# A change to a kernel

A Trainium2 kernel in raw Bass. Each change is traced through the code before it is run; then its result is given, and at the end why.

## The inputs

From the reference program:

~~~python
kernel_name = 'mk_early_fusion_embed_d1_tok_img768_r4_2b1ecd'
~~~

The reference program's inputs, by name, type and shape:

~~~text
x: float32 [64, 3, 224, 224]
x_txt: int32 [64, 32]
L0_tok_ln_gamma: float32 [3840]
L0_tok_ln_beta: float32 [3840]
L0_tok_W: float32 [3840, 192]
L0_tok_b: float32 [192]
L0_txt_tok_table: float32 [50257, 192]
L0_txt_pos_table: float32 [16, 192]
L0_txt_carry_W: float32 [192, 192]
L0_attn_Wqkv_w: float32 [576, 192]
L0_attn_Wqkv_b: float32 [576]
L0_attn_Wproj_w: float32 [192, 192]
L0_attn_Wproj_b: float32 [192]
L0_ffn_w1: float32 [768, 192]
L0_ffn_g1: float32 [192]
L0_ffn_w2: float32 [192, 768]
L0_ffn_g2: float32 [768]
~~~

## The kernel

This version passes the check below. Parts that the changes do not touch are left out, as marked.

~~~python
from contextlib import ExitStack
import concourse.bass as bass
from concourse import mybir
F32 = mybir.dt.float32
BF16 = mybir.dt.bfloat16
F16 = mybir.dt.float16
I32 = mybir.dt.int32
ALU = mybir.AluOpType
ACT = mybir.ActivationFunctionType
AX_X = mybir.AxisListType.X
IMAGES, CH, SIDE, PATCH = 64, 3, 224, 16
GRID = SIDE // PATCH
IMG_TOK, TXT_TOK, DIM = GRID * GRID, 32, 192
TOK = IMG_TOK + TXT_TOK
SHIFTS = 5
PATCH_DIM = PATCH * PATCH * SHIFTS * CH
HEADS, HD = 12, 16
HIDDEN = 4 * DIM
BASE = 16
ROWS_A = 8
TA = ROWS_A * GRID
TBI = IMG_TOK - TA
TB = TOK - TA
HALF = DIM // 2
GROUPS, PER = 3, 4
OFFS = PATCH // 2 + 1
LO, HI = CH * (PATCH + 2), 64 + CH * (PATCH + 2)
SK = TOK + TB
NCH = HIDDEN // 128
MAGIC16 = 1536.0
# ... lines 31 to 45 stand in the diff
    with ctx:
        def sb(name, shape, dt=F32):
            return ctx.enter_context(nc.sbuf_tensor(name, shape, dt))
        def sem(name):
            return ctx.enter_context(nc.semaphore(name))
# ... lines 51 to 59 left out
        ident = consts[:, 0:128]
        mult, mult_root = consts[:, 256:256 + OFFS], consts[:, 256 + OFFS:256 + MULT]
# ... lines 62 to 69 stand in the diff
        front_st = sb("front_st", [128, 16])
        ln_st = sb("ln_st", [128, 32])
        tok_t = sb("tok_t", [128, 2, DIM])
        xn = sb("xn", [128, 2, DIM])
        xnT = sb("xnT", [128, 2, TOK])
        wq_pad = sb("wq_pad", [128, 2, GROUPS, 128])
# ... lines 76 to 90 stand in the diff
        w2t = sb("w2t", [128, NCH, DIM], F16)
        isw = sb("isw", [128, 10])
        colsum = sb("colsum", [128, 3])
        idx = sb("idx", [128, IMAGES * TXT_TOK // 128], I32)
# ... lines 95 to 127 left out
        gel = part(probs_f, 0, 4 * HIDDEN).rearrange("p (b t d) -> p b t d", b=2, t=2)
# ... lines 129 to 131 left out
        q1 = part(xpix[0][:, :], 768, DIM).bitcast(F16).rearrange("p (t d) -> p t d", t=2)
        q1T = part(xpix[0][:, :], 960, 2 * TB).bitcast(F16).rearrange("p (t c k) -> p t c k", t=2, c=2)
        q2T = part(xpix[0][:, :], 1192, NCH * TB).bitcast(F16).rearrange("p (t c k) -> p t c k", t=2, c=NCH)
        v2 = part(xpix[1][:, :], 0, 4 * HIDDEN).rearrange("p (b t d) -> p b t d", b=2, t=2)
# ... lines 136 to 144 stand in the diff
        s_setw = sem("setup_weights_loaded")
        s_gam = sem("gamma_loaded")
# ... lines 147 to 166 left out
        s_statrd = sem("patch_stats_read")
        s_front = sem("patch_products_ready")
        s_tokrd = sem("patch_products_read")
# ... lines 170 to 176 left out
        s_xts = sem("normalised_transposed_copied")
        s_qp = sem("queries_ready")
        s_vp = sem("values_ready")
# ... lines 180 to 187 stand in the diff
        s_mt = sem("maxima_transposed")
        s_aux = sem("mask_and_maxima_copied")
        s_s2 = sem("scores_ready")
        s_p = sem("probabilities_ready")
        s_o = sem("attended_ready")
        s_oc = sem("attended_copied")
        s_at = sem("attended_normalised")
        s_z = sem("projection_ready")
        s_h2 = sem("attention_added")
# ... lines 197 to 205 left out
        f_v2 = sem("gelu_weighted")
# ... lines 207 to 212 left out
        f_vc = sem("vector_chain_ffn")
        s_apart = {eng: sem(f"waits_apart_{name}") for eng, name in ((nc.vector, "vector"), (nc.gpsimd, "pool"))}
# ... lines 215 to 227 stand in the diff
        def apart(eng):
            eng.sem_inc(s_apart[eng], 1)
# ... lines 230 to 232 left out
        def _(sp):
            sp.dma_start(consts[:, :], cf).then_inc(s_const, 16)
            sp.dma_start(cb_f, cb).then_inc(s_const, 16)
# ... lines 236 to 270 left out
            for c in range(2):
                rows = slice(c * HALF, (c + 1) * HALF)
                sp.dma_start(smallw[0:HALF, c, :], carry[rows, :]).then_inc(s_setw, 16)
                sp.dma_start(smallw[0:HALF, 2 + c, :], qkv_w[rows, :]).then_inc(s_setw, 16)
                sp.dma_start(smallw[0:HALF, 4 + c, :], proj_w[rows, :]).then_inc(s_setw, 16)
                sp.dma_start(w2n[0:HALF, c * HIDDEN:(c + 1) * HIDDEN], w2[rows, :]).then_inc(s_ffw, 16)
            sp.dma_start(rowb[0:1, 0:DIM], tok_b.rearrange("(a d) -> a d", a=1)).then_inc(s_setw, 16)
            sp.dma_start(posn[0:BASE, :], pos).then_inc(s_setw, 16)
            sp.dma_start(g1_b[:, :], g1.partition_broadcast(128)).then_inc(s_setw, 16)
            sp.dma_start(g2_b[:, :], g2.partition_broadcast(128)).then_inc(s_setw, 16)
            sp.wait_ge(s_zero, 5)
            sp.dma_start(bias_q[HALF:HALF + 1, :], qkv_b[0:DIM].rearrange("(a d) -> a d", a=1)).then_inc(s_setw, 16)
            for g in range(GROUPS):
                lo = PER * HD * g
                sp.dma_start(wq_pad[HALF:HALF + 1, 0, g, :].rearrange("p (j d) -> p j d", j=PER)[:, :, 0:HD],
                             qkv_b[lo:lo + PER * HD].rearrange("(a j d) -> a j d", a=1, j=PER)).then_inc(s_setw, 16)
# ... lines 287 to 290 left out
            def load_pixels(n, par):
                buf = xpix[par][:, :].rearrange("p (h w) -> p h w", h=GRID)
                rows = x[bass.ds(n, 1)].rearrange("a c (h i) w -> (a c) i h w", i=PATCH)
                for first, col in ((0, 0), (64, 1)):
                    for c in range(CH):
                        sp.dma_start(buf[first + PATCH * c:first + PATCH * (c + 1), :, 0:SIDE - col],
                                     rows[c][:, :, col:]).then_inc(s_x[par], 16)
                    sp.dma_start(buf[first + 48:first + 51, 1:GRID, 0:SIDE - col],
                                 rows[:, PATCH - 1, 0:GRID - 1, col:]).then_inc(s_x[par], 16)
                    sp.dma_start(buf[first + 51:first + 54, 0:GRID - 1, 0:SIDE - col],
                                 rows[:, 0, 1:GRID, col:]).then_inc(s_x[par], 16)
            sp.wait_ge(s_pad, 3)
            load_pixels(0, 0)
            sp.wait_ge(s_vset, V_SETUP)
            for k in range(4):
                dst = h_all[TBI:TB, :].rearrange("p (g k t d) -> p g k t d", k=4, t=2, d=DIM)[:, :, k, 1, :]
                sp.dma_start(dst, gath[32 * k:32 * k + 32, :, :]).then_inc(s_text, 16)
            sp.wait_ge(s_pad, 4)
            load_pixels(1, 1)
            def next_pixels(m, par):
# ... lines 311 to 330 stand in the diff
                    sp.dma_start(out[bass.ds(n, 1), lo:hi, :].rearrange("a t d -> (a t) d"),
                                 y[0:hi - lo, tile, :]).then_inc(f_out, 16)
            sp.wait_ge(f_out, 32 * IMAGES)
# ... lines 334 to 336 left out
        def _(pool):
# ... lines 338 to 346 left out
            def sides(m, par, count):
                pool.wait_ge(s_x[par], 16 * XDMA * count)
                edge = [t.rearrange("p (h w) -> p h w", h=GRID) for t in (side[par][:, :], xpix[par][:, :])]
                src = edge[1][:, :, PATCH - 1:SIDE - 1:PATCH]
                after(pool, s_lrstd, m)
                apart(pool)
                nc.gpsimd.tensor_copy(edge[0][0:LO, :, 1:GRID], src[0:LO]).then_inc(s_side, 1)
                pool.wait_ge(s_side, 2 * m + 1)
                apart(pool)
                nc.gpsimd.tensor_copy(edge[0][64:HI, :, 0:GRID - 1], src[64:HI]).then_inc(s_side, 1)
                pool.wait_ge(s_side, 2 * m + 2)
            def add_squares(m):
                pool.wait_ge(s_sq, m + 1)
                after(pool, s_stat, m)
                for k, (out_, a, b) in enumerate(((xsq[0:HI, 0:4, :], xsq[0:HI, 0:4, :], xsq[0:HI, 4:8, :]),
                                                  (xsq[0:HI, 0:2, :], xsq[0:HI, 0:2, :], xsq[0:HI, 2:4, :]),
                                                  (xsq[0:HI, 0, :], xsq[0:HI, 0, :], xsq[0:HI, 1, :]),
                                                  (ssq_sb[0:HI, :], xsq[0:HI, 0, :], xsq[0:HI, 8, :]))):
                    nc.gpsimd.tensor_tensor(out_, a, b, ALU.add).then_inc(s_ssq, 1)
                    pool.wait_ge(s_ssq, 4 * m + k + 1)
            def roots(m):
                pool.wait_ge(s_fvar, m + 1)
                nc.gpsimd.tensor_tensor(front_st[:, 8:10], front_st[:, 6:8], expo[:, 0:2],
                                        ALU.pow).then_inc(s_frstd, 1)
                pool.wait_ge(s_lvar, m + 1)
                nc.gpsimd.tensor_tensor(ln_st[:, 18:20], ln_st[:, 16:18], expo[:, 0:2],
                                        ALU.pow).then_inc(s_lrstd, 1)
            pool.wait_ge(s_pad, 3)
            pool.wait_ge(s_gath, 16 * N_G)
            sides(0, 0, 1)
            pool.wait_ge(s_tset, T_SETUP)
# ... lines 378 to 395 stand in the diff
                    nc.gpsimd.tensor_tensor(ff_st[:, b, 20:24], ff_st[:, b, 16:20], expo[:, 0:4],
                                            ALU.pow).then_inc(f_r1, 1)
                if not (isinstance(i, int) and (i < 0 or i >= IMAGES)):
                    after(pool, f_q2, i - 1)
                    for tile, P in enumerate((TA, TB)):
                        pool.wait_ge(f_g, 2 * i + tile + 1)
                        if tile == 0:
# ... lines 403 to 410 stand in the diff
            ffn_step(1, 1)
            ffn_step(2, 0)
            ffn_step(3, 1)
            with pool.Fori(2, PAIRS - 1) as t:
# ... lines 415 to 420 left out
        def _(dve):
            V = nc.vector
            steps = [0]
            def step(ins):
                steps[0] += 1
                ins.then_inc(s_vset, 1)
                dve.wait_ge(s_vset, steps[0])
# ... lines 428 to 434 left out
            step(V.memset(gel_sum[:, :, :], 1.0))
            step(V.memset(xnT[HALF:HALF + 1, :, :], 1.0))
# ... lines 437 to 442 stand in the diff
            step(V.tensor_copy(ident_h[:, :], ident))
            step(V.tensor_copy(w_eff[:, :, DIM:DIM + 1], mult.unsqueeze(2)))
# ... lines 445 to 532 left out
            links = [0, None]
            def link(ins):
                links[0] += 1
                ins.then_inc(s_vc, 1)
                dve.wait_ge(s_vc, links[1] + links[0])
            def front(m, between=None):
# ... lines 539 to 545 left out
                last.then_inc(s_statrd, 1)
                dve.wait_ge(s_statrd, m + 1)
# ... lines 548 to 553 left out
                last.then_inc(s_tokrd, 1)
                dve.wait_ge(s_tokrd, m + 1)
# ... lines 556 to 568 left out
                V.tensor_scalar(ln_st[:, 16:18], ln_st[:, 13:16:2], EPS_LN, None, ALU.add).then_inc(s_lvar, 1)
# ... lines 570 to 572 left out
                after(dve, s_xt, m)
                for tile, P in enumerate((TA, TB)):
                    last = V.tensor_scalar(xn[0:P, tile, :], h_all[0:P, hcols(m, tile)],
                                           ln_st[0:P, 12 + 2 * tile:13 + 2 * tile],
# ... lines 577 to 638 stand in the diff
                flinks[0] += 1
                ins.then_inc(f_vc, 1)
                dve.wait_ge(f_vc, flinks[1] + flinks[0])
            def ffn_step(i, b, new=True, mid=True, last_=True, skipped=0):
# ... lines 643 to 673 left out
                if last_:
# ... lines 675 to 677 left out
                    for tile, P in enumerate((TA, TB)):
                        end = V.scalar_tensor_tensor(y[0:P, tile, :], ps[0:P, 1, tile * 256:tile * 256 + DIM],
# ... lines 680 to 687 left out
                if new or mid:
# ... lines 689 to 694 left out
                    V.scalar_tensor_tensor(st[:, 36:40], st[:, 32:36], 127.0, st[:, 20:24],
                                           ALU.mult, ALU.mult).then_inc(f_sc, 1)
# ... lines 697 to 704 left out
            dve.wait_ge(s_h2, IMAGES)
# ... lines 706 to 719 left out
        def _(act):
            A = nc.scalar.activation
            def edge_squares(m, par, count):
                act.wait_ge(s_x[par], 16 * XDMA * count)
                after(act, s_ssq, 4 * m)
                act.wait_ge(s_side, 2 * (m + 1))
                pixels = xpix[par][0:HI, :].rearrange("p (t m e) -> p e m t", m=8, e=2)[:, 0]
                for o in (0, 7):
                    A(xsq[0:HI, o, :], pixels[:, o, :], ACT.Square, scale=mult_root[0:HI, o:o + 1])
                A(xsq[0:HI, 8, :], side[par][0:HI, :], ACT.Square, scale=mult_root[0:HI, 8:9])
# ... lines 730 to 783 stand in the diff
                act.wait_ge(s_wsrc[s], 16 * W_LOADS[s])
                for j in range(PATCH):
                    last = A(wraw[s][0:CH * PATCH, j, :], wraw[s][0:CH * PATCH, j, :], ACT.Copy,
# ... lines 787 to 790 left out
            spare = ps[:, 1:4, :].rearrange("p b k -> p (b k)")
            A(spare[:, 0:NCH * DIM], w1n, ACT.Abs, accum_out=colsum[:, 0:1]).then_inc(s_abs, 1)
            act.wait_ge(s_abs, 1)
            A(spare[0:HALF, 0:2 * HIDDEN], w2n[0:HALF], ACT.Abs, accum_out=colsum[0:HALF, 1:2]).then_inc(s_abs, 1)
# ... lines 795 to 809 stand in the diff
                    act.wait_ge(f_sc, i + 2)
                    after(act, f_t2, i - 1)
                ins = A(q2[0:P, tile, :], v2[0:P, 1 - b, tile, :], ACT.Copy, bias=MAGIC16,
# ... lines 813 to 815 left out
            def ffn_step(i, b, new=True, mid=True):
                m, j = i + 1, i - 1
                if new:
                    act.wait_ge(f_t1, m + 1)
                    after(act, f_m1, 2 * m)
                    for tile, P in enumerate((TA, TB)):
                        src = bank16(0, 4 * TB, F16).rearrange("p (t c k) -> p t c k", t=2, c=2)
# ... lines 823 to 834 left out
                if mid:
                    act.wait_ge(f_t2, j + 1)
                    after(act, f_m2, j)
                    for tile, P in enumerate((TA, TB)):
                        src = bank16(6 + tile, NCH * TB, F16).rearrange("p (c k) -> p c k", c=NCH)
# ... lines 840 to 847 left out
            act.wait_ge(s_h2, IMAGES)
# ... lines 849 to 860 left out
        def _(pe):
            MM, TR = nc.tensor.matmul, nc.tensor.transpose
            def patches(m, par, count, first, end):
                if first == 0:
                    pe.wait_ge(s_x[par], 16 * XDMA * count)
                    pe.wait_ge(s_side, 2 * (m + 1))
                    after(pe, s_tokrd, m)
                for i in range(first, end):
                    tile, o = i // OFFS, i % OFFS
                    lo, P = ((0, TA), (TA, TBI))[tile]
                    if o < 8:
                        src = xpix[par][0:HI, :].rearrange("p (t k) -> p t k", k=PATCH)[:, lo:lo + P, 2 * o]
                    else:
                        src = side[par][0:HI, lo:lo + P]
                    last = MM(ps_tok[tile][0:P, :], src, w_eff[0:HI, o, :], start=(o == 0), stop=(o == OFFS - 1))
                if end == 2 * OFFS:
                    last.then_inc(s_front, 1)
# ... lines 878 to 890 left out
            for g in range(GROUPS):
                for r in range(2):
                    lo = (g % 2) * DIM + r * HALF
# ... lines 894 to 897 left out
            pe.wait_ge(s_vset, READY2)
            for c in range(2):
                dst = bank16(6 + c, HIDDEN, F16)
# ... lines 901 to 904 left out
            pe.wait_ge(s_vset, READY2 + 8)
            for k in range(NCH):
                dst = bank16(6 + k // 3, 3 * DIM, F16)
                for r in range(2):
                    lo = (k % 3) * DIM + r * HALF
# ... lines 910 to 912 left out
            pe.wait_ge(s_vset, READY2 + 1)
# ... lines 914 to 916 left out
            pe.wait_ge(s_vset, READY2 + 6)
            for c in range(2):
                MM(ps[:, 4, 0:DIM], posTr[0:HALF, c, :], carryT[0:HALF, c, :], start=(c == 0), stop=False)
            MM(ps[:, 4, 0:DIM], rev, posn[0:BASE, :], start=False, stop=True).then_inc(s_tset, 1)
            pe.wait_ge(s_vset, READY2 + 12)
            MM(ps[:, 5, 0:DIM], ones[0:1, :], rowb[0:1, 0:DIM], start=True, stop=True).then_inc(s_tset, 1)
            pe.wait_ge(s_vset, V_SETUP)
            def square_turn(m):
                pe.wait_ge(s_ssq, 4 * (m + 1))
                for tile, (lo, P) in enumerate(((0, TA), (TA, TBI))):
                    last = MM(ps_stat[0:P, tile:tile + 1], ssq_sb[0:HI, lo:lo + P], ones[0:HI, 0:1],
                              start=True, stop=True)
# ... lines 929 to 1013 stand in the diff
            def project(n):
# ... lines 1015 to 1076 stand in the diff
                dst = bank16(0, 4 * TB, F16).rearrange("p (t c k) -> p t c k", t=2, c=2)
                for tile, P in enumerate((TA, TB)):
                    for c in range(2):
                        last = TR(dst[0:HALF, tile, c, 0:P], q1[0:P, tile, c * HALF:(c + 1) * HALF],
# ... lines 1081 to 1093 left out
            def turn_second(n):
                pe.wait_ge(f_q2, n + 1)
                after(pe, f_t2s, n)
                for tile, P in enumerate((TA, TB)):
                    dst = bank16(6 + tile, NCH * TB, F16).rearrange("p (c k) -> p c k", c=NCH)
# ... lines 1099 to 1118 left out
            pe.wait_ge(s_h2, IMAGES)
# ... lines 1120 to 1131 left out
def shape_constants():
# ... lines 1133 to 1138 left out
    count = np.zeros((LO, 18), np.float32)
# ... lines 1140 to 1146 left out
    mult = np.zeros((128, OFFS), np.float32)
    mult[0:LO, 0:8] = count[:, 1:17:2]
    mult[64:HI, 0:8] = count[:, 2:17:2]
    mult[0:LO, 8], mult[64:HI, 8] = count[:, 0], count[:, 17]
    assert (mult[:, 1:7] == mult[:, 1:2]).all()
    cf[:, 256:256 + MULT] = np.concatenate([mult, np.sqrt(mult)], axis=1)
# ... lines 1153 to 1167 stand in the diff
        'L0_attn_Wproj_b', 'L0_ffn_w1', 'L0_ffn_g1', 'L0_ffn_w2', 'L0_ffn_g2']
def kernel(**inputs):
    import numpy as np
# ... lines 1171 to 1180 left out
        args.append(nc.dram_tensor(name, a.shape, F32, kind="ExternalInput").ap())
# ... lines 1182 to 1185 left out
~~~

## The check

Each version is built for the chip and then run in the instruction-level simulator with its race detector on. The run must end, and the outputs must be finite and agree with the reference within bounds. A version can fail by a data race, a semaphore race, a deadlock, NaN or inf, wrong values, a read of memory that it has not written, or a refusal by the build. The simulator fills memory that was never written with NaN and refuses most reads of bytes that still belong to an earlier tile.

## Change 1, to the kernel above

~~~diff
--- before.py
+++ after.py
@@ -31,15 +31,17 @@
 MAGIC32 = 12582912.0
 NEG = -4.0e10
 EPS_LN, EPS_RMS = 1e-5, 1e-6
-READY1, READY2 = 35, 51
+READY1, READY2 = 36, 52
 N_W = HIDDEN * DIM
 MULT = 2 * OFFS
 C_F32 = 128 + 128 + MULT + 128 + 1
-STEP = 2
-STEPS = HEADS // STEP
+PAIR = 2
+STEPS = HEADS // PAIR
 Q_SPAN = 32768.0
-C_AUX = HEADS * TB
-C_MASK = C_AUX + 3 * 128
+C_SEL = GROUPS * TB
+C_MASK = C_SEL + TB
+DENS = GROUPS * TOK
+SPREAD = 18
 def build(nc, x, x_txt, gamma, beta, tok_w, tok_b, table, pos, carry, qkv_w, qkv_b,
           proj_w, proj_b, w1, g1, w2, g2, cf, cb, out):
     ctx = ExitStack()
@@ -62,8 +64,9 @@
         rev = consts[0:BASE, 256 + MULT:384 + MULT]
         low_rows = consts[:, 384 + MULT:C_F32]
         maskc = sb("maskc", [128, C_MASK], BF16)
-        aux_w = maskc[:, 0:C_AUX].rearrange("p (h k) -> p h k", h=HEADS)
-        mrows = maskc[:, C_AUX:C_MASK].rearrange("p (t k) -> p t k", t=3)
+        sel = maskc[:, 0:C_SEL].rearrange("p (g k) -> p g k", g=GROUPS)
+        tri = maskc[:, C_SEL:C_MASK]
+        nmax = sb("nmax", [128, 2, 128], BF16)
         ident_b = sb("ident_b", [128, 128], BF16)
         ident_h = sb("ident_h", [128, 128], F16)
         ones = sb("ones", [128, 128])
@@ -76,15 +79,18 @@
         bias_q = sb("bias_q", [128, DIM])
         fold = sb("fold", [128, PER * HD], F16)
         wp_pad = sb("wp_pad", [128, GROUPS, DIM])
-        q_hi = sb("q_hi", [128, GROUPS, TOK], F16)
-        q_lo = sb("q_lo", [128, GROUPS, TOK], F16)
-        q_mix = sb("q_mix", [128, GROUPS, TOK], F16)
+        q_hi = [sb(f"q_hi{i}", [128, GROUPS, TOK], F16) for i in range(2)]
+        q_lo = [sb(f"q_lo{i}", [128, GROUPS, TOK], F16) for i in range(2)]
+        q_mix = [sb(f"q_mix{i}", [128, GROUPS, TOK], F16) for i in range(2)]
         vaug = sb("vaug", [128, 2, HEADS, 32])
         aux = sb("aux", [128, SK], BF16)
         probs = sb("probs", [128, GROUPS, PER, SK])
         o_sb = sb("o_sb", [128, GROUPS, TOK])
         rden = sb("rden", [128, GROUPS, TOK])
         aT = sb("aT", [128, GROUPS, TOK])
+        den = sb("den", [PER * SPREAD, DENS // SPREAD])
+        den_inv = sb("den_inv", [PER * SPREAD, DENS // SPREAD])
+        den_rows = nc.dram_tensor("den_rows", (PER * SPREAD, DENS // SPREAD), F32, kind="Internal").ap()
         g1_b = sb("g1_b", [128, DIM])
         g2_b = sb("g2_b", [128, HIDDEN])
         w1t = sb("w1t", [128, 2, HIDDEN], F16)
@@ -136,9 +142,9 @@
         gsq = xsq[:, :, :].rearrange("p o t -> p (o t)")[:, 0:2 * HIDDEN].rearrange("p (t d) -> p t d", t=2)
         ps = ctx.enter_context(nc.psum_tensor("ps", [128, 8, 512], F32))
         ps_tok = [ps[:, 0, 0:DIM + 1], ps[:, 0, 256:256 + DIM + 1]]
-        ps_stat = ps[:, 1, IMG_TOK:IMG_TOK + 2]
-        ps_q = ps[:, 4:6, :].rearrange("p b (s k) -> p (b s) k", s=2)[:, 0:GROUPS, 0:TOK]
-        ps_o = [ps[:, 3, 0:TOK], ps[:, 0, 0:TOK], ps[:, 1, 256:256 + TOK]]
+        ps_stat = ps[:, 0, 200:202]
+        ps_q = ps[:, 2:4, :].rearrange("p b (s k) -> p (b s) k", s=2)[:, 0:GROUPS, 0:TOK]
+        ps_o = ps_q
         def bank16(b, n, dt):
             return ps[:, b, 0:n // 2].bitcast(dt)
         s_const = sem("constants_loaded")
@@ -180,8 +186,10 @@
         s_q = sem("queries_high_ready")
         s_mix = sem("queries_mixed")
         s_lo = sem("queries_low_ready")
+        s_den = sem("denominators_spread")
         s_rc = sem("denominators_inverted")
-        s_sh = sem("denominators_moved")
+        s_row = sem("inverses_stored")
+        s_sh = sem("inverses_broadcast")
         s_v = sem("values_copied")
         s_s1 = sem("max_scores_ready")
         s_mx = sem("maxima_ready")
@@ -215,13 +223,13 @@
         block = ctx.enter_context(nc.Block())
         PAIRS = IMAGES // 2
         XDMA = 10
-        S1R = 6
-        MXK = S1R + 1
+        MXR = 3
+        OCS = 2
         V_FRONT = 5
         COLSUM = 11
-        V_SETUP, T_SETUP = 68, 9
+        V_SETUP, T_SETUP = 69, 9
         W_LOADS = [3, 3, 3, 6, 6]
-        S1_ROUNDS = [(0, 2, 0, 3), (0, 0, 0, 3), (1, 2, 0, 2), (1, 0, 0, 2), (1, 2, 2, 3), (1, 0, 2, 3)]
+        S1_ROUNDS = [(0, 0, 3), (1, 0, 2), (1, 2, 3)]
         def after(eng, s, value):
             if not (isinstance(value, int) and value <= 0):
                 eng.wait_ge(s, value)
@@ -311,20 +319,37 @@
                 sp.wait_ge(s_front, m + 1)
                 sp.wait_ge(s_sq, m + 1)
                 load_pixels(m + 2, par)
-            def move_inverses(n):
-                for k, groups in enumerate((slice(0, 2), slice(2, 3))):
-                    sp.wait_ge(s_rc, GROUPS * n + k + 2)
-                    for j in range(PER):
-                        sp.dma_start(rden[32 * j:32 * j + HD, groups, :],
-                                     rden[32 * j + HD:32 * j + 2 * HD, groups, :]).then_inc(s_sh, 16)
+            def turn_denominators(n):
+                sp.wait_ge(s_oc, OCS * (n + 1))
+                for j in range(PER):
+                    row = 32 * j + HD
+                    sp.dma_start(den[SPREAD * j:SPREAD * (j + 1), :],
+                                 o_sb[row:row + 1, :, :].rearrange("p g k -> p (g k)")
+                                 .rearrange("p (s k) -> p s k", s=SPREAD)).then_inc(s_den, 16)
+                sp.wait_ge(s_rc, n + 1)
+                sp.dma_start(den_rows, den_inv[:, :]).then_inc(s_row, 16)
+                sp.wait_ge(s_row, 16 * (n + 1))
+                after(sp, s_at, n)
+                for j in range(PER):
+                    src = den_rows[SPREAD * j:SPREAD * (j + 1), :].rearrange("s k -> (s k)")
+                    sp.dma_start(rden[32 * j:32 * j + 32, :, :].rearrange("p g k -> p (g k)"),
+                                 src.partition_broadcast(32)).then_inc(s_sh, 16)
             next_pixels(0, 0)
             next_pixels(1, 1)
-            with sp.Fori(0, PAIRS - 2) as t:
+            next_pixels(2, 0)
+            def step_images(n, par, old=True, load=True):
+                if old:
+                    turn_denominators(n)
+                if load:
+                    next_pixels(n + 3, par)
+            step_images(0, 1)
+            step_images(1, 0)
+            with sp.Fori(1, PAIRS - 3) as t:
                 for par in range(2):
-                    move_inverses(2 * t + par)
-                    next_pixels(2 * t + par + 2, par)
-            for n in range(IMAGES - 4, IMAGES):
-                move_inverses(n)
+                    step_images(2 * t + par, 1 - par)
+            step_images(IMAGES - 6, 1)
+            for n in range(IMAGES - 5, IMAGES):
+                step_images(n, None, load=False)
             with sp.Fori(0, IMAGES) as n:
                 sp.wait_ge(f_y, n + 1)
                 for tile, (lo, hi) in enumerate(((0, TA), (TA, TOK))):
@@ -378,18 +403,21 @@
             nc.gpsimd.memset(xpix[1][:, :], 0.0).then_inc(s_pad, 1)
             pool.wait_ge(s_pad, 4)
             add_squares(0)
-            roots(0)
-            sides(1, 1, 1)
-            add_squares(1)
-            def pair(t):
+            def step_images(n, par, count, newer=True, newest=True):
+                if newer:
+                    roots(n + 2)
+                if newest:
+                    sides(n + 3, par, count)
+                    add_squares(n + 3)
+            step_images(-2, 1, 1)
+            step_images(-1, 0, 2)
+            step_images(0, 1, 2)
+            step_images(1, 0, 3)
+            with pool.Fori(1, PAIRS - 2) as t:
                 for par in range(2):
-                    roots(2 * t + par + 1)
-                    sides(2 * t + par + 2, par, t + 2)
-                    add_squares(2 * t + par + 2)
-            pair(0)
-            with pool.Fori(1, PAIRS - 1) as t:
-                pair(t)
-            roots(IMAGES - 1)
+                    step_images(2 * t + par, 1 - par, t + 2 + par)
+            step_images(IMAGES - 4, 1, PAIRS)
+            step_images(IMAGES - 3, 0, None, newest=False)
             def ffn_step(i, b, new=True, mid=True):
                 if new or mid:
                     pool.wait_ge(f_var, i + 2)
@@ -403,8 +431,11 @@
                             pool.wait_ge(f_r1, i + 2)
                         else:
                             pool.wait_ge(f_v2, 2 * i + 1)
-                        nc.gpsimd.tensor_tensor(v2[0:P, b, tile, :], gel[0:P, b, tile, :], g2_b[0:P, :],
-                                                ALU.mult).then_inc(f_v2, 1)
+                        for lo in range(0, HIDDEN, HIDDEN // 4):
+                            cols = slice(lo, lo + HIDDEN // 4)
+                            last = nc.gpsimd.tensor_tensor(v2[0:P, b, tile, cols], gel[0:P, b, tile, cols],
+                                                           g2_b[0:P, cols], ALU.mult)
+                        last.then_inc(f_v2, 1)
                     pool.wait_ge(f_v2, 2 * i + 2)
             ffn_step(-1, 1, mid=False)
             ffn_step(0, 0, mid=False)
@@ -437,6 +468,7 @@
             step(V.memset(vaug[:, :, :, :], 1.0))
             step(V.memset(colsum[:, :], 0.0))
             assert steps[0] == COLSUM
+            step(V.memset(nmax[:, :, :], 0.0))
             dve.wait_ge(s_const, 32)
             step(V.tensor_copy(maskc[:, :], cb_f))
             step(V.tensor_copy(ident_b[:, :], ident))
@@ -577,62 +609,66 @@
                                            ln_st[0:P, 18 + tile:19 + tile], ALU.subtract, ALU.mult)
                 last.then_inc(s_xn, 1)
                 assert links[0] == V_FRONT, links[0]
-            def split_queries(m):
+            def split_queries(m, b):
                 dve.wait_ge(s_q, m + 1)
-                V.scalar_tensor_tensor(q_mix[:, :, :], q_hi[:, :, :], low_rows, ps_q, ALU.mult,
+                V.scalar_tensor_tensor(q_mix[b][:, :, :], q_hi[b][:, :, :], low_rows, ps_q, ALU.mult,
                                        ALU.add).then_inc(s_mix, 1)
-                V.tensor_tensor(q_lo[:, :, :], ps_q, q_hi[:, :, :], ALU.subtract).then_inc(s_lo, 1)
-            def maxima(n, in_between):
-                neg = [mrows[0:TB, t, 116:128] for t in (0, 2)]
-                after(dve, s_mt, n)
-                for r, (t, j0, g0, g1) in enumerate(S1_ROUNDS):
-                    k = (TA, TOK)[t]
-                    dve.wait_ge(s_s1, S1R * n + r + 1)
-                    dst = neg[t].rearrange("p (g j) -> p j g", j=PER)[:, j0:j0 + 2, g0:g1]
-                    src = ps[0:TB, 4 + j0:6 + j0, 0:(g1 - g0) * k].rearrange("p b (g k) -> p b g k", k=k)
-                    V.tensor_reduce(dst, src, AX_X, ALU.max, negate=True).then_inc(s_mx, 1)
-                    if r == 2:
-                        in_between()
-                dve.wait_ge(s_mx, MXK * n + MXK - 1)
-                V.tensor_copy(mrows[0:TB, 1, 116:128], neg[1]).then_inc(s_mx, 1)
-            def invert(n, k):
-                dve.wait_ge(s_oc, GROUPS * n + k + 1)
-                V.reciprocal(rden[:, k, :], o_sb[:, k, :]).then_inc(s_rc, 1)
+                V.tensor_tensor(q_lo[b][:, :, :], ps_q, q_hi[b][:, :, :], ALU.subtract).then_inc(s_lo, 1)
+            def maxima(n, r):
+                t, g0, g1 = S1_ROUNDS[r]
+                k = (TA, TOK)[t]
+                if r == 0:
+                    after(dve, s_mt, n)
+                dve.wait_ge(s_s1, MXR * n + r + 1)
+                dst = nmax[0:TB, t, :].rearrange("p (j s) -> p j s", j=PER)[:, :, g0:g1]
+                src = ps[0:TB, 4:4 + PER, 0:(g1 - g0) * k].rearrange("p b (g k) -> p b g k", k=k)
+                V.tensor_reduce(dst, src, AX_X, ALU.max, negate=True).then_inc(s_mx, 1)
+            def invert(n):
+                dve.wait_ge(s_den, 16 * PER * (n + 1))
+                V.reciprocal(den_inv[:, :], den[:, :]).then_inc(s_rc, 1)
             def normalise(n):
-                dve.wait_ge(s_sh, 32 * PER * (n + 1))
+                dve.wait_ge(s_sh, 16 * PER * (n + 1))
                 after(dve, s_z, n)
                 V.tensor_tensor(aT[:, :, :], o_sb[:, :, :], rden[:, :, :], ALU.mult).then_inc(s_at, 1)
             def add_attention(n):
                 dve.wait_ge(s_z, n + 1)
                 for tile, P in enumerate((TA, TB)):
                     rows = h_all[0:P, hcols(n, tile)]
-                    last = V.tensor_tensor(rows, ps[0:P, 3, tile * 256:tile * 256 + DIM], rows, ALU.add)
+                    last = V.tensor_tensor(rows, ps[0:P, 1, tile * 256:tile * 256 + DIM], rows, ALU.add)
                 last.then_inc(s_h2, 1)
-            def step_images(n, old=True, new=True):
-                if new:
-                    links[:] = [0, (n + 1) * V_FRONT]
-                    front(n + 1)
+            def step_images(n, b, prev=True, old=True, new=True, newer=True):
+                def between():
+                    if prev:
+                        normalise(n - 1)
+                    if new:
+                        split_queries(n + 1, b)
+                if newer:
+                    links[:] = [0, (n + 2) * V_FRONT]
+                    front(n + 2, between)
+                else:
+                    between()
+                if prev:
+                    add_attention(n - 1)
+                if new:
+                    maxima(n + 1, 0)
+                    maxima(n + 1, 1)
                 if old:
-                    for k in range(GROUPS):
-                        invert(n, k)
-                if new:
-                    split_queries(n + 1)
-                    maxima(n + 1, lambda: old and normalise(n))
-                else:
-                    normalise(n)
-                if old:
-                    add_attention(n)
+                    invert(n)
+                if new:
+                    maxima(n + 1, 2)
             dve.wait_ge(s_text, 64)
-            step_images(-1, old=False)
-            step_images(0)
-            step_images(1)
-            def pair(t):
+            step_images(-2, 1, prev=False, old=False, new=False)
+            step_images(-1, 0, prev=False, old=False)
+            step_images(0, 1, prev=False)
+            step_images(1, 0)
+            with dve.Fori(1, PAIRS - 2) as t:
                 for par in range(2):
-                    step_images(2 * t + par)
-            with dve.Fori(1, PAIRS - 1) as t:
-                pair(t)
-            step_images(IMAGES - 2)
-            step_images(IMAGES - 1, new=False)
+                    step_images(2 * t + par, 1 - par)
+            step_images(IMAGES - 4, 1)
+            step_images(IMAGES - 3, 0)
+            step_images(IMAGES - 2, 1, newer=False)
+            step_images(IMAGES - 1, 0, new=False, newer=False)
+            step_images(IMAGES, 1, old=False, new=False, newer=False)
             F_LINKS = 6 + 1
             flinks = [0, None]
             def flink(ins):
@@ -730,54 +766,55 @@
             def inner_squares(m, par):
                 pixels = xpix[par][0:HI, :].rearrange("p (t m e) -> p e m t", m=8, e=2)[:, 0]
                 A(xsq[0:HI, 1:7, :], pixels[:, 1:7, :], ACT.Square, scale=mult_root[0:HI, 1:2]).then_inc(s_sq, 1)
-            def exps(n, first, end):
-                for k in range(first, end):
-                    act.wait_ge(s_s2, STEPS * n + k + 1)
-                    after(act, s_o, GROUPS * n)
-                    A(probs[0:TB, k // 2, 2 * (k % 2):2 * (k % 2) + 2, :],
-                      ps[0:TB, 4 + 2 * (k % 2):6 + 2 * (k % 2), 0:SK], ACT.Exp,
+            def exps(n, g):
+                act.wait_ge(s_s2, GROUPS * n + g + 1)
+                after(act, s_o, GROUPS * n)
+                for e in range(2):
+                    A(probs[0:TB, g, 2 * e:2 * e + 2, :], ps[0:TB, 4 + 2 * e:6 + 2 * e, 0:SK], ACT.Exp,
                       scale=isw[0:TB, 7:8]).then_inc(s_p, 1)
             def copy_turned(m):
                 act.wait_ge(s_xt, m + 1)
                 after(act, s_qp, m)
-                A(xnT[0:HALF, :, :], ps[0:HALF, 2, 0:2 * TOK].rearrange("p (c k) -> p c k", c=2),
+                A(xnT[0:HALF, :, :], ps[0:HALF, 1, 0:2 * TOK].rearrange("p (c k) -> p c k", c=2),
                   ACT.Copy).then_inc(s_xts, 1)
-            def copy_attended(n, k):
-                act.wait_ge(s_o, GROUPS * n + k + 1)
+            def copy_attended(n, lo, hi):
+                act.wait_ge(s_o, GROUPS * n + hi)
                 after(act, s_at, n)
-                A(o_sb[:, k, :], ps_o[k], ACT.Copy).then_inc(s_oc, 1)
-            def high_queries(m):
+                A(o_sb[:, lo:hi, :], ps_o[:, lo:hi, :], ACT.Copy).then_inc(s_oc, 1)
+            def high_queries(m, b):
                 act.wait_ge(s_qp, m + 1)
-                after(act, s_s2, STEPS * m)
-                A(q_hi[:, :, :], ps_q, ACT.Copy).then_inc(s_q, 1)
+                A(q_hi[b][:, :, :], ps_q, ACT.Copy).then_inc(s_q, 1)
             def copy_values(m):
                 act.wait_ge(s_vp, m + 1)
                 after(act, s_o, GROUPS * m)
                 A(vaug[0:TB, :, :, 0:HD],
-                  ps[0:TB, 2, :].rearrange("p (t d) -> p t d", t=2)[:, :, 0:DIM]
+                  ps[0:TB, 1, :].rearrange("p (t d) -> p t d", t=2)[:, :, 0:DIM]
                   .rearrange("p t (h d) -> p t h d", d=HD), ACT.Copy, scale=isw[0:TB, 8:9]).then_inc(s_v, 1)
             def copy_maxima(m):
                 act.wait_ge(s_mt, m + 1)
-                after(act, s_s2, STEPS * m)
-                A(aux[:, :], bank16(2, SK, BF16), ACT.Copy).then_inc(s_aux, 1)
-            def step_images(n, par, count, old=True, new=True, newest=True):
+                after(act, s_s2, GROUPS * m)
+                A(aux[:, :], bank16(1, SK, BF16), ACT.Copy).then_inc(s_aux, 1)
+            def step_images(n, b, par, count, old=True, new=True, newer=True, newest=True):
                 if old:
-                    exps(n, 0, 4)
-                    copy_attended(n, 0)
-                    exps(n, 4, STEPS)
-                if new:
-                    copy_turned(n + 1)
+                    exps(n, 0)
+                if new:
+                    high_queries(n + 1, b)
                 if old:
-                    copy_attended(n, 1)
-                    copy_attended(n, 2)
+                    exps(n, 1)
+                    exps(n, 2)
+                if newer:
+                    copy_turned(n + 2)
+                if old:
+                    copy_attended(n, 0, 2)
                 if newest:
-                    edge_squares(n + 2, par, count)
-                if new:
-                    high_queries(n + 1)
+                    edge_squares(n + 3, par, count)
+                if old:
+                    copy_attended(n, 2, 3)
+                if new:
+                    copy_values(n + 1)
                 if newest:
-                    inner_squares(n + 2, par)
-                if new:
-                    copy_values(n + 1)
+                    inner_squares(n + 3, par)
+                if new:
                     copy_maxima(n + 1)
             act.wait_ge(s_gam, 16 * N_GAM)
             for s in (1, 2):
@@ -795,15 +832,17 @@
             act.wait_ge(s_vset, V_SETUP)
             edge_squares(0, 0, 1)
             inner_squares(0, 0)
-            step_images(-1, 1, 1, old=False)
-            def pair(t):
+            step_images(-2, 1, 1, 1, old=False, new=False)
+            step_images(-1, 0, 0, 2, old=False)
+            step_images(0, 1, 1, 2)
+            step_images(1, 0, 0, 3)
+            with act.Fori(1, PAIRS - 2) as t:
                 for par in range(2):
-                    step_images(2 * t + par, par, t + 2)
-            pair(0)
-            with act.Fori(1, PAIRS - 1) as t:
-                pair(t)
-            step_images(IMAGES - 2, 0, None, newest=False)
-            step_images(IMAGES - 1, 1, None, new=False, newest=False)
+                    step_images(2 * t + par, 1 - par, 1 - par, t + 2 + par)
+            step_images(IMAGES - 4, 1, 1, PAIRS)
+            step_images(IMAGES - 3, 0, 0, None, newest=False)
+            step_images(IMAGES - 2, 1, 1, None, newer=False, newest=False)
+            step_images(IMAGES - 1, 0, 0, None, new=False, newer=False, newest=False)
             def quantise(i, b, tile):
                 P = (TA, TB)[tile]
                 if tile == 0:
@@ -929,85 +968,88 @@
                 last.then_inc(s_stat, 1)
             def turn(n):
                 pe.wait_ge(s_xn, n + 1)
-                after(pe, s_aux, n)
+                after(pe, s_h2, n - 2)
                 for c in range(2):
                     for tile, P in enumerate((TA, TB)):
                         lo = c * TOK + tile * TA
-                        last = TR(ps[0:HALF, 2, lo:lo + P], xn[0:P, tile, c * HALF:(c + 1) * HALF], ident[0:P, 0:P])
+                        last = TR(ps[0:HALF, 1, lo:lo + P], xn[0:P, tile, c * HALF:(c + 1) * HALF], ident[0:P, 0:P])
                 last.then_inc(s_xt, 1)
             def queries(n):
                 pe.wait_ge(s_xts, n + 1)
-                after(pe, s_p, STEPS * n - 1)
+                after(pe, s_oc, OCS * (n - 1))
                 for g in range(GROUPS):
                     for c in range(2):
                         K = HALF + 1 - c
                         last = MM(ps_q[:, g, :], wq_pad[0:K, c, g, :],
                                   xnT[0:K, c, :], start=(c == 0), stop=(c == 1))
                 last.then_inc(s_qp, 1)
-            def token_values(n):
+            def token_values(n, b, newer):
                 pe.wait_ge(s_mix, n + 1)
+                if newer:
+                    pe.wait_ge(s_xts, n + 2)
+                else:
+                    pe.wait_ge(s_h2, n - 1)
                 for tile, lo in enumerate((0, TA)):
                     for g in range(GROUPS):
                         at = tile * 256 + g * PER * HD
-                        last = MM(ps[0:TB, 2, at:at + PER * HD], q_mix[:, g, lo:lo + TB], fold[:, :],
+                        last = MM(ps[0:TB, 1, at:at + PER * HD], q_mix[b][:, g, lo:lo + TB], fold[:, :],
                                   start=True, stop=True)
                 last.then_inc(s_vp, 1)
-            def score_round(n, r):
-                t, j0, g0, g1 = S1_ROUNDS[r]
+            def score_round(n, b, r):
+                t, g0, g1 = S1_ROUNDS[r]
                 if r == 0:
                     pe.wait_ge(s_mix, n + 1)
                     after(pe, s_p, STEPS * n)
-                elif r == 1:
-                    pe.wait_ge(s_lo, n + 1)
                 else:
-                    pe.wait_ge(s_mx, MXK * n + r - 1)
+                    pe.wait_ge(s_mx, MXR * n + r)
                 lo, hi, k, first = (0, TB, TA, 0) if t == 0 else (TA, TOK, TOK, TA)
-                tri = mrows[0:TB, 2 * t, 0:k - first].unsqueeze(1).to_broadcast([TB, g1 - g0, k - first])
-                out_ = [ps[0:TB, 4 + j0 + e, 0:(g1 - g0) * k].rearrange("p (g k) -> p g k", k=k) for e in range(2)]
-                for e in range(2):
-                    MM(out_[e][:, :, first:], ident_b[0:TB, 0:TB], tri, start=True, stop=False,
+                ahead = tri[0:TB, 0:k - first].unsqueeze(1).to_broadcast([TB, g1 - g0, k - first])
+                out_ = [ps[0:TB, 4 + j, 0:(g1 - g0) * k].rearrange("p (g k) -> p g k", k=k) for j in range(PER)]
+                for j in range(PER):
+                    MM(out_[j][:, :, first:], ident_b[0:TB, 0:TB], ahead, start=True, stop=False,
                        skip_group_check=True)
                 for g in range(g0, g1):
-                    for e in range(2):
-                        rows = slice(32 * (j0 + e), 32 * (j0 + e) + 32)
-                        last = MM(out_[e][:, g - g0, :], q_mix[rows, g, lo:hi], q_hi[rows, g, 0:k],
+                    for j in range(PER):
+                        rows = slice(32 * j, 32 * j + 32)
+                        last = MM(out_[j][:, g - g0, :], q_mix[b][rows, g, lo:hi], q_hi[b][rows, g, 0:k],
                                   start=False, stop=True, skip_group_check=True)
                 last.then_inc(s_s1, 1)
             def turn_maxima(n):
-                pe.wait_ge(s_mx, MXK * n + MXK)
+                pe.wait_ge(s_mx, MXR * (n + 1))
                 pe.wait_ge(s_v, n + 1)
-                dst = bank16(2, SK, BF16)
-                for k, (lo, P) in enumerate(((0, TA), (TA, TB), (TOK, TB))):
-                    last = TR(dst[:, lo:lo + P], mrows[0:P, k, :], ident_b[0:P, 0:P])
+                dst = bank16(1, SK, BF16)
+                for lo, P, t in ((0, TA, 0), (TA, TB, 1), (TOK, TB, 1)):
+                    last = TR(dst[:, lo:lo + P], nmax[0:P, t, :], ident_b[0:P, 0:P])
                 last.then_inc(s_mt, 1)
-            def scores(n, k):
-                if k == 0:
+            def scores(n, b, g):
+                if g == 0:
                     pe.wait_ge(s_aux, n + 1)
-                elif k > 1:
-                    pe.wait_ge(s_p, STEPS * n + k - 1)
-                g, j0 = k // 2, STEP * (k % 2)
-                for e in range(STEP):
-                    MM(ps[0:TB, 4 + j0 + e, 0:SK], aux_w[:, PER * g + j0 + e, :], aux[:, :], start=True, stop=False,
+                    pe.wait_ge(s_lo, n + 1)
+                else:
+                    pe.wait_ge(s_p, STEPS * n + 2 * g)
+                for j in range(PER):
+                    both = ps[0:TB, 4 + j, 0:2 * TOK].rearrange("p (a k) -> p a k", a=2)[:, :, 0:TB]
+                    MM(both, tri[0:TB, 0:TB], ident_b[0:TB, 0:TB].unsqueeze(1).to_broadcast([TB, 2, TB]),
+                       start=True, stop=False, skip_group_check=True)
+                for j in range(PER):
+                    rows = slice(32 * j, 32 * j + 32)
+                    MM(ps[0:TB, 4 + j, 0:SK], sel[rows, g, :], aux[rows, :], start=False, stop=False,
                        skip_group_check=True)
                 for lo, hi, at in ((0, TOK, 0), (TA, TOK, TOK)):
-                    for part_ in (q_hi, q_lo):
-                        for e in range(STEP):
-                            rows = slice(32 * (j0 + e), 32 * (j0 + e) + 32)
-                            last = MM(ps[0:TB, 4 + j0 + e, at:at + hi - lo], part_[rows, g, lo:lo + TB],
-                                      q_mix[rows, g, lo:hi], start=False, stop=(part_ is q_lo and lo > 0),
+                    for part_ in (q_hi[b], q_lo[b]):
+                        for j in range(PER):
+                            rows = slice(32 * j, 32 * j + 32)
+                            last = MM(ps[0:TB, 4 + j, at:at + hi - lo], part_[rows, g, lo:lo + TB],
+                                      q_mix[b][rows, g, lo:hi], start=False, stop=(part_ is q_lo[b] and lo > 0),
                                       skip_group_check=True)
                 last.then_inc(s_s2, 1)
             def values(n, g, new):
                 pe.wait_ge(s_p, STEPS * n + 2 * g + 2)
-                if g == 0:
-                    after(pe, s_h2, n)
-                if g == 1 and new:
-                    pe.wait_ge(s_tokrd, n + 2)
-                if g == 2 and new:
-                    pe.wait_ge(s_statrd, n + 2)
+                if g == 0 and new:
+                    pe.wait_ge(s_lo, n + 2)
                 for tile, (lo, K, at, end) in enumerate(((0, TA, 0, TOK), (TA, TB, TOK, SK))):
                     for j in range(PER):
-                        last = MM(ps_o[g][32 * j:32 * j + 32, lo:TOK], vaug[0:K, tile, PER * g + j, :],
+                        last = MM(ps_o[32 * j:32 * j + 32, g, lo:TOK], vaug[0:K, tile, PER * g + j, :],
                                   probs[0:K, g, j, at:end], start=(tile == 0), stop=(tile == 1),
                                   skip_group_check=True)
                 last.then_inc(s_o, 1)
@@ -1015,62 +1057,58 @@
                 pe.wait_ge(s_at, n + 1)
                 for tile, (lo, P) in enumerate(((0, TA), (TA, TB))):
                     for g in range(GROUPS):
-                        last = MM(ps[0:P, 3, tile * 256:tile * 256 + DIM], aT[:, g, lo:lo + P], wp_pad[:, g, :],
+                        last = MM(ps[0:P, 1, tile * 256:tile * 256 + DIM], aT[:, g, lo:lo + P], wp_pad[:, g, :],
                                   start=(g == 0), stop=(g == GROUPS - 1))
                 last.then_inc(s_z, 1)
-            P1, P2, P3, P4 = 11, 13, 14, 17
-            def step_images(n, par, count, old=True, new=True, newest=True):
+            P1, P2, P3, P4 = 4, 8, 12, 16
+            def step_images(n, b, par, count, prev=True, old=True, new=True, newer=True, newest=True):
+                def part_of_patches(first, end):
+                    if newest:
+                        patches(n + 3, par, count, first, end)
                 if old:
-                    for k in range(STEPS):
-                        scores(n, k)
-                        if k == 3:
-                            values(n, 0, new)
-                if new:
-                    turn(n + 1)
+                    scores(n, 1 - b, 0)
+                if newer:
+                    square_turn(n + 2)
+                if new:
+                    queries(n + 1)
                 if old:
+                    scores(n, 1 - b, 1)
+                if prev:
+                    project(n - 1)
+                if old:
+                    scores(n, 1 - b, 2)
+                    values(n, 0, new)
                     values(n, 1, new)
+                if newer:
+                    turn(n + 2)
+                part_of_patches(0, P1)
+                if old:
                     values(n, 2, new)
                 if new:
-                    queries(n + 1)
-                if newest:
-                    if old:
-                        pe.wait_ge(s_oc, GROUPS * n + 2)
-                    patches(n + 2, par, count, 0, P1)
-                if new:
-                    score_round(n + 1, 0)
-                    token_values(n + 1)
-                    score_round(n + 1, 1)
-                if newest:
-                    patches(n + 2, par, count, P1, P2)
-                if new:
-                    score_round(n + 1, 2)
-                if newest:
-                    patches(n + 2, par, count, P2, P3)
-                if new:
-                    score_round(n + 1, 3)
-                if old:
-                    project(n)
-                if new:
-                    score_round(n + 1, 4)
-                    score_round(n + 1, 5)
-                if newest:
-                    patches(n + 2, par, count, P3, P4)
+                    token_values(n + 1, b, newer)
+                    score_round(n + 1, b, 0)
+                part_of_patches(P1, P2)
+                if new:
+                    score_round(n + 1, b, 1)
+                part_of_patches(P2, P3)
+                if new:
+                    score_round(n + 1, b, 2)
+                part_of_patches(P3, P4)
                 if new:
                     turn_maxima(n + 1)
-                if newest:
-                    patches(n + 2, par, count, P4, 2 * OFFS)
-                    square_turn(n + 2)
-            square_turn(0)
-            step_images(-1, 1, 1, old=False)
-            step_images(0, 0, 2)
-            step_images(1, 1, 2)
-            def pair(t):
+                part_of_patches(P4, 2 * OFFS)
+            step_images(-2, 1, 1, 1, prev=False, old=False, new=False)
+            step_images(-1, 0, 0, 2, prev=False, old=False)
+            step_images(0, 1, 1, 2, prev=False)
+            step_images(1, 0, 0, 3)
+            with pe.Fori(1, PAIRS - 2) as t:
                 for par in range(2):
-                    step_images(2 * t + par, par, t + 2)
-            with pe.Fori(1, PAIRS - 1) as t:
-                pair(t)
-            step_images(IMAGES - 2, 0, None, newest=False)
-            step_images(IMAGES - 1, 1, None, new=False, newest=False)
+                    step_images(2 * t + par, 1 - par, 1 - par, t + 2 + par)
+            step_images(IMAGES - 4, 1, 1, PAIRS)
+            step_images(IMAGES - 3, 0, 0, None, newest=False)
+            step_images(IMAGES - 2, 1, 1, None, newer=False, newest=False)
+            step_images(IMAGES - 1, 0, 0, None, new=False, newer=False, newest=False)
+            step_images(IMAGES, 1, 1, None, old=False, new=False, newer=False, newest=False)
             def turn_first(n):
                 pe.wait_ge(f_q1, n + 1)
                 after(pe, f_t1s, n)
@@ -1153,15 +1191,11 @@
     for r in range(128):
         cf[BASE - 1 - r % BASE, 256 + MULT + r] = 1
     cb = np.zeros((128, C_MASK), np.float32)
-    sel = cb[:, 0:C_AUX].reshape(128, HEADS, TB)
-    for h in range(HEADS):
-        sel[0:TB, h, :] = np.eye(TB)
-        sel[TB + h, h, :] = 1
-    masks = cb[:, C_AUX:].reshape(128, 3, 128)
+    sel = cb[:, 0:C_SEL].reshape(128, GROUPS, TB)
+    for g in range(GROUPS):
+        sel[g::32, g, :] = 1
     q = np.arange(TB)
-    ahead = np.where(q[None, :] > q[:, None], NEG, 0)
-    masks[0:TB, 0, 0:TB] = ahead
-    masks[0:TB, 2, 0:TB] = ahead
+    cb[0:TB, C_SEL:] = np.where(q[None, :] > q[:, None], NEG, 0)
     return cf, cb
 _INS = ['x', 'x_txt', 'L0_tok_ln_gamma', 'L0_tok_ln_beta', 'L0_tok_W', 'L0_tok_b', 'L0_txt_tok_table',
         'L0_txt_pos_table', 'L0_txt_carry_W', 'L0_attn_Wqkv_w', 'L0_attn_Wqkv_b', 'L0_attn_Wproj_w',
~~~

### Trace

1. Hunks, in order.
   - Constants: READY1/READY2 +1, `C_SEL`, smaller `C_MASK`, `DENS`, `SPREAD`.
   - `sel`, `tri` and `nmax` replace `aux_w` and `mrows`.
   - `q_hi`, `q_lo`, `q_mix` become pairs; `den`, `den_inv` and DRAM `den_rows` are new.
   - `ps_stat` moves to bank 0, columns 200:202. `ps_q` and `ps_o` share banks 2-3. Bank 1 takes turns, values, maxima and projection. Scores stay in 4-7.
   - Semaphores `s_den` and `s_row` are new; `S1_ROUNDS` has three rounds.
   - SP: `turn_denominators` and a deeper pixel schedule. Pool: patches run three images ahead, and the FFN product is split in four. DVE, ACT and PE: schedules rewritten. Host: `cb` rebuilt.

2. Sizes: GRID=14, TA=112, TBI=84, TB=116, TOK=228, SK=344. `C_SEL`=348, `C_MASK`=464. `DENS`=684 and 684/18=38, so `den` is [72,38]. Bytes per partition: q pairs +4104, `maskc` -2624, `nmax` +512, den tiles +304, net +2296. Too many allocations are hidden to form the total.

3. Setup counts: one memset of `nmax` is added after `assert steps[0] == COLSUM`, so later steps shift by 1. READY1, READY2 and `V_SETUP` (69) shift too, and COLSUM stays at 11. Consistent.

4. Maxima layout: `nmax` viewed as (j s) with s=32 puts head (g,j) in column 32j+g. The transpose puts it on `aux` partition 32j+g. Host `sel[g::32, g, :] = 1` selects it inside `rows` 32j..32j+31. The other columns are zero from the memset, so K=32 reads no unwritten byte. The transposes write 112, 116 and 116 bf16 at even starts 0, 112, 228, so every pair is an aligned word.

5. Score mask: lhsT `tri` with rhs identity gives out[m,n]=tri[n,m], which is NEG for key m > query n. Columns 0:116 and 228:344 get it, correct for keys 0.. and keys 112... Do the middle columns start clean? `start=True` clears the whole bank's bits, so the `sel` matmul overwrites 116:228 and adds elsewhere. Each j has its own bank. In `score_round`, 3x112=336 and 2x228=456 columns fit 512.

6. Bank 1. In step n, `project(n-1)` follows `scores(n,0)`, whose `s_aux` n+1 closes ACT's last read. `turn(n+2)` waits `s_h2` >= n, so add_attention(n-1) has read. `token_values(n+1)` waits `s_xts` n+3, the copy of n+2. `turn_maxima` waits `s_v`. Tail: step 62 waits `s_h2` 62. In step 64 `project(63)` waits `s_at` 64; normalise(63) is behind add_attention(62) on DVE's FIFO.

7. Banks 2-3. `queries(n+1)` waits `s_oc` 2n, both copies of image n-1. ACT reads, then DVE after `s_q`. `values(n,0)` waits `s_lo` n+2, after DVE's last read. Can `copy_attended(n,0,2)` meet `values(n,2)`? Groups 0 and 1 lie in bank 2, group 2 in bank 3, so no. A start in group 1 clears bits only after group 0 is complete.

8. Banks 4-7: exps give 2 increments per g, 6 per image. `scores(n,g)` waits 6n+2g; `score_round(n+1,0)` waits 6(n+1); later rounds wait 3(n+1)+r on `s_mx`. Two ACT reads and one DVE reduce never share a phase.

9. q pairs: `high_queries(m)` lost its `s_s2` wait. Readers of slot m%2 are the PE matmuls of image m-2, issued before `queries(m)`. The Trainium skill's TensorE page has matmuls completing in program order, so `s_qp` m+1 covers them. b: step -1 writes image 0 in slot 0; step 0 reads 1-b=0. Middle step n=2t has b=1 for image 2t+1. Step 63 has b=0 and reads slot 1, image 63.

10. Denominators. SP waits `s_oc` 2(n+1) and issues four DMAs into `den`; DVE waits 64(n+1), the full count. `den` is rewritten only after `s_rc` n+1. `den_inv` is rewritten only after the next `s_den`, later than `s_row`. The DRAM row is read after `s_row` 16(n+1), as a dependent DMA requires. Could n+1 overwrite `den_rows` under the broadcasts? The next `s_oc` needs `s_at` n+1, which needs `s_sh` 64(n+1). `rden` waits `s_at` n and all 128 partitions are filled. Source [1,18,38] against [18,38] holds equal elements inside one partition row; whether the builder wants equal rank is not shown.

11. Pixels. SP loads 2, 3, 4, then step n loads n+5: last n=58 loads 63 into buffer 1. Loop t 1..28 covers n 2..57. Counts: n=2t+par needs (n+3)//2+1 = t+2+par; n=60 gives 32=PAIRS. PE, ACT, Pool and DVE loops cover 2..59. Pool roots run 0..63 and DVE fronts 0..63.

12. Cycle check at step 0. DVE front(2) needs square_turn(2), issued after scores(0,0). `between` needs `s_q` 2, ACT after exps(0,0). PE values(0,0) needs `s_lo` 2, then turn(2) needs `s_xn` 3. Pool roots(2), then sides(3), let ACT edge_squares(3) and PE patches(3) go. Then copy_attended(0,2,3), SP den, DVE invert(0), maxima(1,2). x3 was loaded before SP's step 0. Step 1 adds normalise(0) on `s_sh` 64, for which SP needs only `s_rc` 1. Step 64 has only project, normalise and add. No cycle.

13. Bank 0. `patches(n+3)` waits `s_tokrd` n+3, and `square_turn(n+2)` comes after patches(n+2) completed, so clearing bits harms no open sum. `s_tokrd` also postdates the stat read. If front(m) read `ps_tok` before its `s_stat` wait, or read `ps_stat` rows 84.. of column 1, the new bank would matter. Those lines (539-545) are left out.

14. Pool FFN: four column slices, increment on the last. Each core works through its own partitions in order, and the last instruction completes when all eight have finished, so f_v2 covers all four. `xsq`, `ssq_sb`, `xnT` and `vaug` keep waits `s_ssq`, `s_stat`, `s_qp`, `s_o` with matching counts. `aux` is guarded by `s_s2` 3m.

15. Weighing: no printed line gives a fault. The riskiest new access is `values(n,0)` writing the banks that hold the queries, closed by `pe.wait_ge(s_lo, n + 2)`. What remains is the move of `ps_stat` into bank 0 beside hidden reads, unseen SBUF space, and the DMA shapes. The forecast is a pass.

Verdict before the run: it passes the check (chance of passing: 70 in 100).

### Result

The version passed the check.

## Why change 1 passed

A near version deadlocked:

~~~text
DeadlockException: Deadlock detected!
simulate(): machine quiescent with 49 timeline(s) still parked — deadlock:
  core 0 I-1654: parked on SemWait { wait: SyncWait { sync_type: semaphore, id: 161, ant_name: Some("inverse_roots_ready"), wait_mode: sem_ge_imm, wait_value: Some(1), wait_reg: None }, receive_overhead_ns: 7 }
  core 0 I-2458: parked on SemWait { wait: SyncWait { sync_type: semaphore, id: 163, ant_name: Some("first_transposed"), wait_mode: sem_ge_imm, wait_value: Some(1), wait_reg: None }, receive_overhead_ns: 8 }
[cut]
~~~

From that version to this one:

~~~diff
--- before.py
+++ after.py
@@ -419,5 +419,4 @@
             step_images(IMAGES - 4, 1, PAIRS)
             step_images(IMAGES - 3, 0, None, newest=False)
-            step_images(IMAGES - 2, 1, None, newest=False)
             def ffn_step(i, b, new=True, mid=True):
                 if new or mid:
~~~

The change makes Pool compute roots two images ahead, through `if newer: roots(n + 2)`, so its last call must stop where DVE stops. DVE calls `front(n + 2, between)` for n = -2 to 61, which is images 0 to 63. Each call makes one `s_lvar` increment, 64 in all. Pool matches this: four opening calls give roots 0 to 3, the loop over n = 2 to 59 gives 4 to 61, and the calls at `IMAGES - 4` and `IMAGES - 3` give 62 and 63.

The near version had one further line, `step_images(IMAGES - 2, 1, None, newest=False)`. There `newer` stays true, so `roots(64)` waits for `s_fvar` 65 and `s_lvar` 65. The latter count is never reached, and the former likely is not either, since its increment is left out. Pool's queue then stops before `ffn_step(-1, 1, mid=False)`. The feed-forward phase needs Pool's power results, so it starves. The message fits: "inverse_roots_ready" is parked at value 1 and "first_transposed" at 1. These are likely downstream waits; the visible part does not show Pool's own wait. The deciding rule comes from the code: a wait above the total of all increments never ends. The deadlock itself comes from the message.

The trace in hindsight. The forecast was right. Step 11 decided it: "Pool roots run 0..63 and DVE fronts 0..63" recounts correctly.

Step 1 is false in "Pool: patches run three images ahead": Pool runs `sides` and `add_squares` three ahead, and `patches` is a PE function. Step 8 is false in "scores(n,g) waits 6n+2g": for g = 0 the waits are `s_aux` n+1 and `s_lo` n+1. Step 9 is false in "Readers of slot m%2 are the PE matmuls": DVE's `split_queries` also reads `q_hi[b]`, covered by `s_lo` m-1 in `scores(m-2, ., 0)`. Step 12 is false in "SP needs only `s_rc` 1": it also waits `s_oc` 2 and `s_row` 16.

Steps 12 and 13 rest on left-out lines of `front`. The result settles SBUF space, the builder's acceptance of the `den` DMA shapes, and bank 0 use in the simulator. A chip run is not run.

To carry over. When a software pipeline is deepened by one image, list the first and last image index of each engine's unrolled prologue, loop and tail, and compare every final wait with the producer's total of increments.
